# A change to a kernel

A Trainium2 kernel in raw Bass. Each change is traced through the code before it is run; then its result is given, and at the end why.

## The inputs

From the reference program:

~~~python
kernel_name = 'mk_gnn_preln_d4_gnn_r16_dd09b7'
~~~

The reference program's inputs, by name, type and shape:

~~~text
x: float32 [6250, 128]
src: int32 [106250]
dst: int32 [106250]
edge_type_500: int32 [106250]
L0_gnn_rel_emb: float32 [500, 128]
L0_gnn_W_neighbor: float32 [128, 128]
L0_gnn_loop_weight: float32 [128, 128]
L1_gnn_W_in: float32 [128, 256]
L1_gnn_b_in: float32 [256]
L1_gnn_router_W: float32 [3, 512, 8]
L1_gnn_router_b: float32 [3, 8]
L1_gnn_weak_W: float32 [3, 4, 256, 256]
L1_gnn_weak_b: float32 [3, 4, 256]
L1_gnn_strong_W1: float32 [3, 4, 256, 512]
L1_gnn_strong_b1: float32 [3, 4, 512]
L1_gnn_strong_W2: float32 [3, 4, 512, 256]
L1_gnn_strong_b2: float32 [3, 4, 256]
L1_gnn_conf_W: float32 [3, 256, 1]
L1_gnn_conf_b: float32 [3, 1]
L1_gnn_W_out: float32 [256, 128]
L1_gnn_b_out: float32 [128]
L2_gnn_W1: float32 [128, 128]
L2_gnn_b1: float32 [128]
L2_gnn_W2: float32 [128, 1]
L2_gnn_b2: float32 [1]
L2_gnn_W4: float32 [128, 128]
L2_gnn_b4: float32 [128]
L3_gnn_Wl: float32 [3, 128, 128]
L3_gnn_bl: float32 [3, 128]
L3_gnn_Wr: float32 [3, 128, 128]
~~~

## The kernel

This version passes the check below. Parts that the changes do not touch are left out, as marked.

~~~python
import concourse.bass as bass
from concourse import mybir
from contextlib import ExitStack, contextmanager
N = 6250
E = 106250
D = 128
H = 256
RELS = 500
NE = 8
NW = 4
P = 128
GROUP = 4
WIN = 64
RING = 16
HALF = RING // 2
GROUPS = RING // GROUP
TILES = -(-E // P)
STEPS = -(-TILES // RING)
ROW = GROUP * P
SETS = -(-E // (ROW * P))
TCOLS = SETS * P * GROUP
GCOLS = SETS * P
NB = -(-N // P) + 1
SPARE_BLOCK = NB - 1
NPAD = NB * P
SPARE = SPARE_BLOCK * P
# ... lines 27 to 33 left out
LANES = 3
# ... lines 35 to 41 left out
TYPE_COLS = 4 * TINY
# ... lines 43 to 47 left out
L2_EPS = 1e-12
LEAST = 1e-35
FP = mybir.dt.float32
# ... lines 51 to 56 stand in the diff
U32 = mybir.dt.uint32
ALU = mybir.AluOpType
ACT = mybir.ActivationFunctionType
# ... lines 60 to 70 left out
def turns(eng, first, end):
    yield from range(first, end)
class Chain:
    def __init__(self, eng, sem):
        self.eng, self.sem, self.n = eng, sem, 0
# ... lines 76 to 81 left out
        self.sem, self.names = sem, names.split()
# ... lines 83 to 89 left out
        self.eng, self.mine, self.i, self.next = eng, mine, i, 0
    def done(self, name, ins, wait=False):
# ... lines 92 to 101 left out
        self.eng.nop(nofuse=True)
def gnn_kernel(nc, t, out):
    ctx = ExitStack()
    with ctx:
        def sb(name, shape, dt=FP):
            return ctx.enter_context(nc.sbuf_tensor(name, shape, dt))
        def dram(name, shape, dt=FP):
            return nc.dram_tensor(name, shape, dt, kind="Internal").ap()
        bank = [ctx.enter_context(nc.semaphore(f"signal{k}")) for k in range(32)]
        gathered = [ctx.enter_context(nc.semaphore(f"gathered{k}")) for k in range(RING)]
# ... lines 112 to 114 left out
        def sbuf(name, shape, dt=FP):
            uses[0] += 1
            return nc.sbuf_tensor(f"{name}_{uses[0]}", shape, dt)
        def psum(name, shape):
            uses[0] += 1
            return nc.psum_tensor(f"{name}_{uses[0]}", shape, FP)
# ... lines 121 to 124 left out
        rows_yh = dram("rows_yh", [NPAD, YH])
# ... lines 126 to 135 left out
        acc = sb("acc", [P, 2, NPAD])
# ... lines 137 to 141 left out
        win = sb("win", [1, GCOLS], I32)
        more = sb("more", [1, 1], I32)
        step_block = sb("step_block", [1, STEPS], I32)
        tail_start = sb("tail_start", [1, 1], I32)
        iota_row0 = sb("iota_row0", [P, P])
        iota_row = sb("iota_row", [P, WIN])
        iota_col0 = sb("iota_col0", [P, 1])
        iota_col = sb("iota_col", [P, 1])
        ident = sb("ident", [P, P])
        ones = sb("ones", [P, P])
# ... lines 152 to 162 left out
        def setup():
            with ExitStack() as tmp:
                ip = tmp.enter_context(psum("setup_ps", [P, 8, 512]))
                stage = acc[:, :, :].rearrange("p a n -> p (a n)")
# ... lines 167 to 177 left out
                minr = part(STEPS, 1)
                endr = part(NB, 1)
                stepr = part(STEPS, 1)
# ... lines 181 to 190 left out
                with phase(nc, bank, "zeroed", "loaded", "filled", "pool_own", "consts", "own_s", "masked",
# ... lines 192 to 224 left out
                    def _(pool):
                        nc.gpsimd.memset(irow[0][:, cols:TCOLS], 0)
                        nc.gpsimd.memset(irow[2][:, cols:TCOLS], 0).then_inc(zeroed, 1)
                        nc.gpsimd.memset(ident[:, :], 0.0).then_inc(pool_own, 1)
# ... lines 229 to 252 left out
                    def _(dve):
# ... lines 254 to 279 left out
                        own(nc.vector.tensor_reduce(minr, basef[:, 0:STEPS * GROUPS].rearrange("o (s g) -> o s g", g=GROUPS),
                                                    AX.X, ALU.min))
                        own(nc.vector.tensor_tensor(touch, minr.unsqueeze(1).to_broadcast([1, NB, STEPS]),
                                                    endr.unsqueeze(2).to_broadcast([1, NB, STEPS]), ALU.is_le))
                        own(nc.vector.tensor_tensor(touch, touch, stepr.unsqueeze(1).to_broadcast([1, NB, STEPS]), ALU.mult))
# ... lines 285 to 288 left out
                        own(nc.vector.tensor_scalar(mayber, mayber, float(2 * STEPS), 1.0, ALU.mult, ALU.add))
                        own(nc.vector.tensor_scalar(timer, timer, mayber, None, ALU.add))
                        own(nc.vector.tensor_tensor(hit, timer.unsqueeze(1).to_broadcast([1, STEPS, NB]),
                                                    stepr.unsqueeze(2).to_broadcast([1, STEPS, NB]), ALU.is_equal))
# ... lines 293 to 295 left out
                        own(nc.vector.tensor_tensor(hit, hit, br.unsqueeze(1).to_broadcast([1, STEPS, NB]), ALU.mult))
# ... lines 297 to 299 left out
                    def _(pe):
# ... lines 301 to 303 left out
                        for k in range(3):
                            for a in range(SETS):
                                for q in range(GROUP):
                                    c = a * ROW + q * P
                                    nc.tensor.transpose(ip[:, SETS * k + a, q * P:(q + 1) * P], frow[k][:, c:c + P],
                                                        ident[:, :])
                        nc.tensor.transpose(ip[0:SETS, 6, 0:P], least, ident[:, :])
                        nc.tensor.transpose(ip[0:1, 7, 0:P], span, ident[:, :]).then_inc(transposed, 1)
        def first_norm():
            with ExitStack() as tmp:
                st = tmp.enter_context(sbuf("st", [P, NB, 6]))
                mean, var, rstd, shift = (tmp.enter_context(sbuf(f"c{k}", [P, NB]))[:, :] for k in range(4))
                acc_all = acc[:, :, :].rearrange("p a n -> p (a n)")
# ... lines 317 to 321 left out
                with phase(nc, bank, "own_s", "var_s", "root", "scaled", "h_done", "first", "second", "left", "third",
# ... lines 323 to 325 left out
                    def _(dve):
                        own = Chain(dve, own_s)
                        with dve.Fori(0, NB) as b:
                            nc.vector.bn_stats(st[:, bass.ds(b, 1), :], x_nodes[:, bass.ds(b, 1), :]).then_inc(own_s, 1)
                        dve.wait_ge(own_s, NB)
                        own.n = NB
                        m0, v0, m1, v1 = st[:, :, 1], st[:, :, 2], st[:, :, 4], st[:, :, 5]
# ... lines 333 to 352 left out
                    def _(act):
# ... lines 354 to 356 left out
                        for q in range(parts):
                            with act.Fori(q * per, (q + 1) * per) as b:
                                one = bass.ds(b, 1)
# ... lines 360 to 364 left out
                            nc.scalar.copy(cut[:, some, 0, :], h_nodes[:, some, :]).then_inc(first, 1)
                            act.wait_ge(left, q + 1)
                            nc.scalar.copy(cut[:, some, 1, :], r_nodes[:, some, :]).then_inc(second, 1)
# ... lines 368 to 379 left out
        def start_sums():
            with phase(nc, bank, "none") as (block, _sems):
                @block.vector
                def _(dve):
                    nc.vector.memset(acc[:, 0, :], 0.0)
                @block.gpsimd
                def _(pool):
                    nc.gpsimd.memset(acc[:, 1, :], 0.0)
        def first_round():
            with phase(nc, bank, "none") as (block, _sems):
                @block.vector
                def _(dve):
                    nc.vector.tensor_copy(win[0:1, :], win_base[0:1, :])
                    nc.vector.tensor_copy(iota_row[:, :], iota_row0[:, 0:WIN])
                    nc.vector.tensor_copy(iota_col[:, :], iota_col0[:, :])
        def next_round():
            with phase(nc, bank, "none") as (block, _sems):
                @block.vector
                def _(dve):
                    nc.vector.tensor_scalar(iota_row[:, :], iota_row[:, :], float(WIN), None, ALU.add)
                    nc.vector.tensor_scalar(iota_col[:, :], iota_col[:, :], float(WIN), None, ALU.add)
                    nc.vector.tensor_scalar(win[0:1, :], win[0:1, :], WIN, SPARE, ALU.add, ALU.min)
        def edge_pass(table, width, work, edge_net=None, prologue=None):
            first_round()
# ... lines 404 to 414 stand in the diff
                         "small_loaded", "large_loaded", "down_loaded"]
                if edge_net:
                    (w2, b2) = edge_net
                    onehot_t = tmp.enter_context(sbuf("onehot_t", [WIN, 2, HALF * P], B16))
                    relb = tmp.enter_context(sbuf("relb", [WIN, 2, HALF * P]))
                    ywin = tmp.enter_context(sbuf("ywin", [WIN, GROUPS, PARTS * D], B16))
                    hidden = tmp.enter_context(sbuf("hidden", [P, GROUP, D]))
                    dot = tmp.enter_context(sbuf("dot", [P, 2, GROUP]))
# ... lines 423 to 436 stand in the diff
                                per_tile(i, k)
                                for one in due:
                                    while one[1] <= k:
                                        one[1] = next(one[0], RING)
                            for w, _ in due:
                                assert next(w, None) is None, "all of a block's work has its place in the step"
                        def when_due(load):
                            return load if work.LATE and eng is not nc.sync else load()
                        def block_at(i):
                            return eng.value_load(step_block[0:1, bass.ds(i, 1)], min_val=0, max_val=SPARE_BLOCK)
                        if loop == "edges":
                            work.credits(eng)
                            step(0, [])
                            if work.LATE:
                                step(1, [work.part(eng, 0, when_due(lambda: block_at(1)), GROUPS + BANKS_FREE)])
                                for i in turns(eng, 2, STEPS):
                                    works = [work.late_part(eng, i - 2, block_at(i - 1) if eng is nc.sync else None, routed=True),
                                             work.part(eng, i - 1, when_due(lambda: block_at(i)), i * GROUPS + BANKS_FREE)]
                                    step(i, works[::-1] if eng is nc.sync else works)
                                for _ in work.late_part(eng, STEPS - 2, block_at(STEPS - 1) if eng is nc.sync else None):
                                    pass
                            else:
                                def full_step(i, per_tile):
                                    b = None if eng is nc.tensor else when_due(lambda: block_at(i))
                                    step(i, [work.part(eng, i - 1, b, i * GROUPS + BANKS_FREE)], per_tile)
                                for i in turns(eng, 1, STEPS - (1 if per_tile_last else 0)):
# ... lines 463 to 468 stand in the diff
                            work.credits(eng)
                            with eng.Fori(0, LAST + 1 - start) as i:
                                b = nc.s_assert_within(start + i, 0, LAST, skip_runtime_bounds_check_because="i ends at LAST")
                                for _ in work.part(eng, i, when_due(lambda: b), None):
                                    pass
                                if work.LATE:
                                    for _ in work.late_part(eng, i, b):
                                        pass
                    BANKS_FREE = 2
                    @block.gpsimd
                    def _(pool):
                        if loop != "edges":
                            return
                        for i in turns(pool, 0, STEPS):
                            for k in range(RING):
                                h, c = divmod(k, HALF)
                                if c == 0:
                                    pool.wait_ge(idx_ready, i * 2 + (h + 1))
# ... lines 487 to 493 stand in the diff
                    def _(act):
                        def load_rel(i, h):
                            act.wait_ge(onehot_ready, (i - 1) * 2 + (h + 1))
                            load_targets(i, h)
                        def load_targets(i, h):
                            act.dma_start(relb[:, h, :].rearrange("p (g j) -> p g j", j=ROW),
                                          rel_rows[bass.ds(i * GROUPS + h * 2, 2), :].unsqueeze(0).to_broadcast((WIN, 2, ROW))
                                          ).then_inc(sem[f"rel_loaded{h}"], 16)
                        def load_window(i, g):
# ... lines 503 to 508 stand in the diff
                        def tile(i, k):
                            g, q = divmod(k, GROUP)
                            if k % HALF == stage_at:
                                for j in range(k // HALF * HALF, (k // HALF + 1) * HALF):
                                    act.wait_ge(gathered[j], i * 16 + 16)
                                act.nop(nofuse=True)
                                stage(i, k // HALF, (i + 1) * RING + k // HALF * HALF)
                            if edge_net and q == 0:
                                if g % 2 == 0:
                                    load_rel(i + 1, g // 2)
                                load_window(i + (g + 2) // GROUPS, (g + 2) % GROUPS)
# ... lines 520 to 525 stand in the diff
                            if edge_net:
# ... lines 527 to 533 stand in the diff
                                act.wait_ge(sem[f"ywin_loaded{k}"], STEPS * 16 + 16)
                    @block.sync
                    def _(sp):
                        if prologue and loop == "edges":
                            prologue(sp, sem["small_loaded"], sem["large_loaded"], sem["down_loaded"])
                        over(sp, lambda i, k: None)
                    @block.vector
                    def _(dve):
                        def one_hots(i, h):
                            dve.wait_ge(tiles_done, i * RING + HALF * (h + 1))
                            cols = rel[:, bass.ds(i * RING + h * HALF, HALF)].unsqueeze(2).to_broadcast([P, HALF, WIN])
                            places = iota_row[:, :].unsqueeze(1).to_broadcast([P, HALF, WIN])
                            if edge_net:
                                dve.wait_ge(sem[f"rel_loaded{h}"], i * 16 + 16)
                                nc.vector.tensor_scalar(onehot_t[:, h, :], relb[:, h, :], iota_col[0:WIN, 0:1], None,
                                                        ALU.is_equal)
                            nc.vector.tensor_tensor(onehot[:, h, :, :], places, cols, ALU.is_equal).then_inc(onehot_ready, 1)
                        def dots(i, g):
                            n = i * (2 * GROUPS) + 2 * g
                            k = g * GROUP
                            dve.wait_ge(sem["z_done"], i * GROUPS + (g + 1))
                            nc.vector.tensor_tensor(hidden[:, :, :], zt[:, g % 2, :, :], ring[:, k:k + GROUP, 0:D],
# ... lines 556 to 564 left out
                        def tile(i, k, ahead=True):
                            g, q = divmod(k, GROUP)
                            if edge_net and q == 0:
                                dve.wait_ge(sem["weight_done"], i * GROUPS + (g + 1))
                                dve.wait_ge(tiles_done, i * RING + GROUP * (g + 3))
                                j = g * GROUP % HALF
                                nc.vector.tensor_tensor(onehot_w[:, g % 2, :, :], onehot[:, g // 2, j:j + GROUP, :],
                                                        weight[:, g % 2, :].unsqueeze(2).to_broadcast([P, GROUP, WIN]),
                                                        ALU.mult).then_inc(sem["weighted"], 1)
                            if q == 0 and g % 2 == 0:
                                one_hots(i + g // 2, 1 - g // 2)
                            if q < GROUP - 1:
# ... lines 577 to 600 stand in the diff
                    def _(pe):
                        def tile_sum(ap, lhs, rhs, first, last=False):
                            return nc.tensor.matmul(ap, lhs, rhs, start=first, stop=last, skip_group_check=True)
                        def hidden_net(i, k):
# ... lines 605 to 608 left out
                            if q == 0:
                                pe.wait_ge(sem[f"ywin_loaded{g}"], i * 16 + 16)
                            for c in range(PARTS):
                                last = nc.tensor.matmul(zt[:, g % 2, q, :], onehot_t[:, g // 2, (k % HALF) * P:(k % HALF + 1) * P],
# ... lines 613 to 632 stand in the diff
                            if k % HALF == 0:
                                pe.wait_ge(onehot_ready, i * 2 + (k // HALF + 1))
                            if q == 0:
                                pe.wait_ge(added, i * GROUPS + (g + 1))
                            burst = width == H
                            if burst and q < GROUP - 1:
                                return
                            for j in range(k - q if burst else k, k + 1):
                                pe.wait_ge(gathered[j], i * 16 + 16)
                                hot = onehot[:, g // 2, j % HALF, :]
                                for a in range(width // D):
                                    for c in range(PARTS):
                                        lo = c * width + a * D
                                        last = tile_sum(sums[:, g % 2, a * WIN:(a + 1) * WIN], ring[:, j, lo:lo + D],
                                                        hot, j % GROUP == 0 and a == 0 and c == 0, j % GROUP == GROUP - 1)
                            if q == GROUP - 1:
                                last.then_inc(tiles_done, GROUP)
                        if loop == "edges":
                            pe.sem_inc(tiles_done, RING)
                            if edge_net:
# ... lines 653 to 659 stand in the diff
                    with phase(nc, bank, *names, pool_dmas=gathered) as (block, sems):
                        programs(block, sems, "edges")
                    next_round()
                with phase(nc, bank, *names) as (block, sems):
# ... lines 664 to 669 stand in the diff
                self.act = Results(sem["act_result"], self.ACT)
                self.dve = Results(sem["dve_result"], self.DVE)
                self.pe2 = self.act2 = self.dve2 = None
# ... lines 673 to 687 left out
                    eng.sem_inc(self.sem["finished"], 1)
                    eng.sem_inc(self.sem["block_out"], 16)
            def part(self, eng, i, b, added):
# ... lines 691 to 696 stand in the diff
                for e, f in ((nc.tensor, self.late_pe), (nc.scalar, self.late_act), (nc.vector, self.late_dve),
                             (nc.sync, self.late_sp)):
                    if e is eng:
                        yield from (f(eng, Maker(eng, self.results(eng)[1], i), i, b, routed) if e is nc.tensor
# ... lines 701 to 709 left out
            def sums_ready(self, m, added):
                if added is not None:
                    m.eng.wait_ge(self.sem["added"], added)
# ... lines 713 to 729 left out
            def norm_dve(self, m, x, s, at):
                m.done("stats", nc.vector.bn_stats(s[:, 0:6], x), wait=True)
                m.eng.nop(nofuse=True)
                m.done("meanvar", nc.vector.bn_aggr(s[:, 6:8], s[:, 0:6]), wait=True)
                m.done("var_eps", nc.vector.tensor_scalar(s[:, 8:9], s[:, 7:8], LN_EPS, None, ALU.add))
                yield at
                m.need(self.act, "norm_root")
                m.done("rstd", nc.vector.reciprocal(s[:, 10:11], s[:, 9:10]), wait=True)
                m.done("shift", nc.vector.scalar_tensor_tensor(out=s[:, 11:12], in0=s[:, 6:7], scalar=-1.0,
                                                               in1=s[:, 10:11], op0=ALU.mult, op1=ALU.mult))
            def norm_act(self, m, x, s, h, at):
                m.need(self.dve, "var_eps")
                m.done("norm_root", nc.scalar.activation(s[:, 9:10], s[:, 8:9], ACT.Sqrt))
                yield at
                m.need(self.dve, "shift")
                m.done("h_row", nc.scalar.activation(h, x, ACT.Relu, bias=s[:, 11:12], scale=s[:, 10:11]))
        def rows_of(table, b, lo=0, hi=None):
            return table[bass.ds(b * P, P), lo:(hi or table.shape[1])]
        class Layer0(Work):
# ... lines 749 to 754 left out
            def buffers(self, tmp):
                s = {n: tmp.enter_context(sbuf(n, [P, w])) for n, w in
                     (("h", D), ("x", D), ("agg", P), ("deg", P), ("ht", P), ("rdeg", P), ("u", D), ("col", 4),
                      ("st", 12), ("h2", D), ("h2t", P), ("row", H), ("left", H))}
                s["cut"] = tmp.enter_context(sbuf("cut", [P, PARTS, H], B16))
                p = {n: tmp.enter_context(psum(n, [P, 512])) for n in ("pa", "pb", "pc")}
                return s, p
            def on_sp(self, sp, m, i, b, added):
# ... lines 763 to 765 left out
                self.stored(m, [(rdeg_dram[:, bass.ds(b * P, P)], s["rdeg"][:, :])])
# ... lines 767 to 773 left out
                yield RING
            def on_act(self, act, m, i, b, added):
                s, p = self.b
                blk = bass.ds(b * P, P)
                self.sums_ready(m, added)
                nc.scalar.copy(s["agg"][:, :], acc[:, 0, blk])
                m.done("sums_in", nc.scalar.copy(s["deg"][:, :], acc[:, 1, blk]), wait=True)
                m.apart()
                nc.scalar.copy(acc[:, 0, blk], zeros[:, :])
                m.done("cleared", nc.scalar.copy(acc[:, 1, blk], zeros[:, :]))
# ... lines 784 to 787 left out
                yield from self.norm_act(m, s["x"][:, :], s["st"], s["h2"][:, :], 8)
                yield 9
                m.need(self.pe, "h2_t")
                m.done("h2_t_sb", nc.scalar.copy(s["h2t"][:, :], p["pa"][:, 0:P]))
            def on_dve(self, dve, m, i, b, added):
# ... lines 793 to 796 left out
                m.done("deg_sb", nc.vector.tensor_copy(node_deg[:, bass.ds(b, 1)], p["pb"][:, P:P + 1]))
                m.done("deg1", nc.vector.tensor_scalar(col[:, 1:2], p["pb"][:, P:P + 1], 1.0, None, ALU.max), wait=True)
                m.done("rdeg", nc.vector.reciprocal(node_rdeg[:, bass.ds(b, 1)], col[:, 1:2]))
# ... lines 800 to 815 left out
                yield from self.norm_dve(m, s["x"][:, :], s["st"], 8)
# ... lines 817 to 839 left out
        class Layer1(Work):
# ... lines 841 to 1042 left out
            def late_pe(self, pe, m, i, b, routed):
# ... lines 1044 to 1057 left out
                for a in range(2):
                    ins = nc.tensor.transpose(p["misc"][:, a * P:(a + 1) * P], s["row"][:, a * P:(a + 1) * P], ident[:, :])
# ... lines 1060 to 1068 left out
                m.done("h2_t", nc.tensor.transpose(p["misc"][:, 0:P], s["hn"][:, :], ident[:, :]))
# ... lines 1070 to 1072 left out
            def late_sp(self, sp, m, i, b):
# ... lines 1074 to 1091 left out
                yield RING
# ... lines 1093 to 1096 left out
            def late_act(self, act, m, i, b):
# ... lines 1098 to 1102 left out
                m.done("row_t_sb", nc.scalar.copy(s["ht2"][:, :, :], p["misc"][:, 0:H].rearrange("p (a j) -> p a j", j=P)))
                yield 7
                m.need(self.dve2, "var_eps")
                m.done("norm_root", nc.scalar.activation(s["st"][:, 9:10], s["st"][:, 8:9], ACT.Sqrt))
                yield 9
                m.need(self.dve2, "shift")
                m.done("h_row", nc.scalar.activation(s["hn"][:, :], s["x"][:, :], ACT.Relu, bias=s["st"][:, 11:12],
                                                     scale=s["st"][:, 10:11]))
                yield 10
                m.need(self.pe2, "h2_t")
                m.done("h2_t_sb", nc.scalar.copy(s["hnt"][:, :], p["misc"][:, 0:P]))
            def late_dve(self, dve, m, i, b):
# ... lines 1115 to 1130 left out
                x, st = s["x"][:, :], s["st"]
                m.done("stats", nc.vector.bn_stats(st[:, 0:6], x), wait=True)
                dve.nop(nofuse=True)
                m.done("meanvar", nc.vector.bn_aggr(st[:, 6:8], st[:, 0:6]), wait=True)
                m.done("var_eps", nc.vector.tensor_scalar(st[:, 8:9], st[:, 7:8], LN_EPS, None, ALU.add))
                yield 8
                m.need(self.act2, "norm_root")
                m.done("rstd", nc.vector.reciprocal(st[:, 10:11], st[:, 9:10]), wait=True)
                m.done("shift", nc.vector.scalar_tensor_tensor(out=st[:, 11:12], in0=st[:, 6:7], scalar=-1.0,
                                                               in1=st[:, 10:11], op0=ALU.mult, op1=ALU.mult))
                yield 12
                m.need(self.pe2, "h2_w")
                dve.wait_ge(self.sem["block_out"], i * 48 + 16)
                m.done("next_y", nc.vector.tensor_copy(s["yh"][:, 0:D], p["misc"][:, 0:D]))
                m.done("y_b1", nc.vector.tensor_tensor(s["u"][:, :], p["misc"][:, 0:D], self.last["b1"], ALU.add), wait=True)
# ... lines 1146 to 1151 stand in the diff
            def __init__(self, w4, b4):
                self.w4, self.b4 = w4, b4
            def buffers(self, tmp):
                s = {n: tmp.enter_context(sbuf(n, [P, w])) for n, w in
                     (("h", D), ("x", D), ("agg", P), ("wsum", P), ("ht", P), ("u", D), ("v", D), ("col", 1),
                      ("st", 12), ("h2", D), ("left", D))}
                s["cut"] = tmp.enter_context(sbuf("cut", [P, PARTS, D], B16))
                p = {n: tmp.enter_context(psum(n, [P, 512])) for n in ("pa", "pb", "pc")}
                return s, p
            def on_sp(self, sp, m, i, b, added):
                s, _ = self.b
                self.loads(m, [(s["h"][:, :], rows_of(rows_yh, b, D, YH)), (s["x"][:, :], rows_of(x_rows, b))])
# ... lines 1164 to 1166 left out
                self.stored(m, [(rows_of(rows128[0], b), s["h2"][:, :])])
# ... lines 1168 to 1170 left out
                yield RING
            def on_act(self, act, m, i, b, added):
                s, _ = self.b
                blk = bass.ds(b * P, P)
                self.sums_ready(m, added)
                nc.scalar.copy(s["agg"][:, :], acc[:, 0, blk])
                m.done("sums_in", nc.scalar.copy(s["wsum"][0:1, :], acc[0:1, 1, blk]), wait=True)
# ... lines 1178 to 1218 stand in the diff
            stage = acc[:, :, :].rearrange("p a n -> p (a n)")
            src_i, dst_i, type_i = (stage[:, k * TCOLS:(k + 1) * TCOLS].bitcast(I32) for k in range(3))
            fine = TCOLS // FINE
            with ExitStack() as tmp:
                def part(name, shape, dt=FP):
# ... lines 1224 to 1234 left out
                ps = tmp.enter_context(psum("begin_ps", [P, 512]))
# ... lines 1236 to 1314 left out
        def first_layer(block_base, column_of, places, begin, embp, wn, wl, w_in, b_in):
# ... lines 1316 to 1319 left out
            sheets = [flat[:, 0:words].bitcast(F16).rearrange("p (s n) -> p s n", n=HALF_COLS),
                      acc[:, :, :].rearrange("p a n -> p (a n)")[:, 0:words].bitcast(F16).rearrange("p (s n) -> p s n", n=HALF_COLS)]
# ... lines 1322 to 1324 left out
            with ExitStack() as tmp:
                def part(name, shape, dt=FP):
                    return tmp.enter_context(sbuf(name, shape, dt))
                held = part("held", [P, HELD, BATCH, LANES, FIELDS])
                hot = part("hot", [P, 2, LANES, 5, TYPE_COLS], B16)
# ... lines 1330 to 1338 left out
                h2, h2t = h_in, ht
                spare = acc[:, :, :].rearrange("p a n -> p (a n)")[:, words:]
# ... lines 1341 to 1345 left out
                st, mv = part("st", [P, 4, 6]), part("mv", [P, 4, 2])
# ... lines 1347 to 1352 left out
                with phase(nc, bank, *names) as (block, sems):
# ... lines 1354 to 1371 left out
                    def _(sp):
                        def load_edges(b):
                            if b >= HELD:
                                sp.wait_ge(hot_done, BATCH * (b - HELD + 1))
                            for n in range(BATCH):
                                at = sp.value_load(begin[0:1, b * BATCH + n:b * BATCH + n + 1], min_val=0,
                                                   max_val=TCOLS * P - LANES * P)
# ... lines 1379 to 1534 left out
                    def _(pe):
# ... lines 1536 to 1630 left out
                        nc.tensor.matmul(deg_ps[:, 0:1], ones[:, :], total[:, :], start=True, stop=True).then_inc(sem["totalled"], 1)
# ... lines 1632 to 1700 left out
        def far_sums(table, tmp, relations=None):
            ring = tmp.enter_context(sbuf("far_ring", [P, GROUP, PARTS * D], B16))
            hot = tmp.enter_context(sbuf("far_hot", [P, GROUP, WIN], B16))
# ... lines 1704 to 1708 left out
            with ExitStack() as own:
                sums = own.enter_context(psum("far_ps", [P, 512]))
# ... lines 1711 to 1723 left out
                with nc.Fori(0, rounds):
                    with phase(nc, bank, "idx_ready", "hot_ready", "summed", "added", pool_dmas=gathered) as (block, sems):
                        idx_ready, hot_ready, summed, added = sems
# ... lines 1727 to 1729 left out
                        def _(act):
                            act.sem_inc(added, 1)
                            with act.Fori(0, steps(act)) as i:
                                act.wait_ge(added, i + 1)
# ... lines 1734 to 1736 left out
                                nc.scalar.copy(idx[:, 0, :], src_idx[:, bass.ds(i * GROUP, GROUP)]).then_inc(idx_ready, 1)
# ... lines 1738 to 1754 left out
                        def _(dve):
                            with dve.Fori(0, steps(dve)) as i:
                                dve.wait_ge(added, i + 1)
                                cols = rel[:, bass.ds(i * GROUP, GROUP)].unsqueeze(2).to_broadcast([P, GROUP, WIN])
                                places = iota_row[:, :].unsqueeze(1).to_broadcast([P, GROUP, WIN])
                                nc.vector.tensor_tensor(hot[:, :, :], places, cols, ALU.is_equal).then_inc(hot_ready, 1)
                                w = dve.value_load(win[0:1, bass.ds(i, 1)], min_val=0, max_val=SPARE)
                                dve.wait_ge(summed, i + 1)
                                nc.vector.tensor_tensor(acc[:, 0:two, bass.ds(w, WIN)], acc[:, 0:two, bass.ds(w, WIN)],
                                                        sums[:, 0:two * WIN].rearrange("p (a j) -> p a j", j=WIN),
                                                        ALU.add).then_inc(added, 1)
# ... lines 1766 to 1784 left out
        def blocks_again(work):
            with ExitStack() as tmp:
                bufs = work.buffers(tmp)
                names = ["added", "finished", "block_in", "block_out", "pe_result", "act_result", "dve_result"]
                with phase(nc, bank, *names) as (block, sems):
                    work.bind(dict(zip(names, sems)), bufs, False)
                    def over(eng):
                        start = eng.value_load(far[0:1, 2:3], min_val=0, max_val=SPARE_BLOCK)
                        work.credits(eng)
                        with eng.Fori(0, SPARE_BLOCK + 1 - start) as i:
                            b = nc.s_assert_within(start + i, 0, SPARE_BLOCK,
                                                   skip_runtime_bounds_check_because="i ends at SPARE_BLOCK")
                            for _ in work.part(eng, i, b, None):
                                pass
# ... lines 1799 to 1810 left out
        def dense_pass(l, w3, bufs):
# ... lines 1812 to 1822 left out
            with ExitStack() as tmp:
                ps = tmp.enter_context(psum("agg_ps", [P, 2, 512]))
                xt_ps, xw_ps, aw_ps, sq_ps = (tmp.enter_context(psum(n, [P, 512])) for n in ("xt_ps", "xw_ps", "aw_ps", "sq_ps"))
                with phase(nc, bank, *names) as (block, sems):
# ... lines 1827 to 1898 left out
                    def _(act):
                        for g in range(halves + 1):
# ... lines 1901 to 1908 left out
                            if g < halves:
                                act.wait_ge(sem["xt_done"], g + 1)
                                nb = len(blocks_of(g))
                                nc.scalar.copy(xt[:, 0:nb * P], xt_ps[:, 0:nb * P]).then_inc(sem["xt_in"], 1)
# ... lines 1913 to 1988 left out
        def dense_layers(lay, w3):
# ... lines 1990 to 2008 left out
            with phase(nc, bank, "stored") as (block, (stored,)):
# ... lines 2010 to 2013 left out
                def _(sp):
                    sp.dma_start(parts128[1][SPARE:NPAD, :], parts128[0][SPARE:NPAD, :]).then_inc(stored, 16)
# ... lines 2016 to 2210 left out
~~~

## The check

Each version is built for the chip and then run in the instruction-level simulator with its race detector on. The run must end, and the outputs must be finite and agree with the reference within bounds. A version can fail by a data race, a semaphore race, a deadlock, NaN or inf, wrong values, a read of memory that it has not written, or a refusal by the build. The simulator fills memory that was never written with NaN and refuses most reads of bytes that still belong to an earlier tile.

## Change 1, to the kernel above

~~~diff
--- before.py
+++ after.py
@@ -51,6 +51,7 @@
 F16 = mybir.dt.float16
 B16 = mybir.dt.bfloat16
 PARTS = 3
+LAST_GROUP = STEPS * GROUPS - 1
 YH = 2 * D
 FR = mybir.dt.float32r
 I32 = mybir.dt.int32
@@ -404,11 +405,11 @@
             n_sums = 2
             rounds = nc.values_load(more[0:1, 0:1], min_val=0, max_val=NPAD // WIN) + 1
             with ExitStack() as tmp:
-                ring = tmp.enter_context(sbuf("ring", [P, RING, YH], FP) if edge_net
+                ring = tmp.enter_context(sbuf("ring", [P, RING, YH + 1], FP) if edge_net
                                          else sbuf("ring", [P, RING, PARTS * width], B16))
                 onehot = tmp.enter_context(sbuf("onehot", [P, 2, HALF, WIN], FP if edge_net else B16))
                 idx = tmp.enter_context(sbuf("idx", [P, 2, HALF], I32))
-                sums = tmp.enter_context(psum("sums", [P, 2, 512]))
+                sums = tmp.enter_context(psum("sums", [P, 2, 256 if edge_net else 512]))
                 bufs = work.buffers(tmp)
                 names = ["idx_ready", "onehot_ready", "tiles_done", "added", "finished", "block_in", "late_in", "block_out",
                          "pe_result", "act_result", "dve_result", "pe_late", "act_late", "dve_late",
@@ -423,14 +424,16 @@
                     weight = tmp.enter_context(sbuf("weight", [P, 2, GROUP]))
                     onehot_w = tmp.enter_context(sbuf("onehot_w", [P, 2, GROUP, WIN]))
                     zt = tmp.enter_context(psum("zt", [P, 2, GROUP, P]))
+                    by_target = tmp.enter_context(psum("by_target", [WIN, 2, 512]))
+                    held_sums = tmp.enter_context(sbuf("held_sums", [WIN, 2, D + 1]))
                     names += ["rel_loaded0", "rel_loaded1", "z_done", "net_own", "dot_done", "weight_done",
-                              "weighted"] + [f"ywin_loaded{g}" for g in range(GROUPS)]
+                              "weighted", "copied", "turned"] + [f"ywin_loaded{g}" for g in range(GROUPS)]
                 def programs(block, sems, loop):
                     sem = dict(zip(names, sems))
                     tiles_done, added, finished = sem["tiles_done"], sem["added"], sem["finished"]
                     idx_ready, onehot_ready = sem["idx_ready"], sem["onehot_ready"]
                     work.bind(sem, bufs, loop == "edges")
-                    def over(eng, per_tile, per_tile_last=None):
+                    def over(eng, per_tile, per_tile_last=None, flush=None):
                         def step(i, works, per_tile=per_tile):
                             due = [[w, 0] for w in works]
                             for k in range(RING):
@@ -463,6 +466,8 @@
                                     full_step(i, per_tile)
                                 if per_tile_last:
                                     full_step(STEPS - 1, per_tile_last)
+                            if flush:
+                                flush()
                             work.leave(eng, STEPS - 1)
                         else:
                             start = eng.value_load(tail_start[0:1, 0:1], min_val=0, max_val=LAST)
@@ -487,7 +492,7 @@
                                 pool.wait_ge(tiles_done, i * RING + (k + 1))
                                 pool.nop(nofuse=True)
                                 nc.gpsimd.indirect_dma_start(
-                                    ring[:, k, :], None, table,
+                                    ring[:, k, 0:YH] if edge_net else ring[:, k, :], None, table,
                                     bass.IndirectOffsetOnAxis(ap=idx[:, h, c:c + 1].bitcast(U32), axis=0),
                                 ).then_inc(gathered[k], 16)
                     @block.scalar
@@ -503,6 +508,11 @@
                             w = act.value_load(win[0:1, bass.ds(i * GROUPS + g, 1)], min_val=0, max_val=SPARE)
                             act.wait_ge(tiles_done, i * RING + GROUP * (g + 1))
                             act.dma_start(ywin[:, g, :], parts_yb[bass.ds(w, WIN), :]).then_inc(sem[f"ywin_loaded{g}"], 16)
+                        def copy_sums(n):
+                            act.wait_ge(tiles_done, RING + GROUP * (n + 1))
+                            if n >= 2:
+                                act.wait_ge(sem["turned"], n - 1)
+                            nc.scalar.copy(held_sums[:, n % 2, :], by_target[:, n % 2, 0:D + 1]).then_inc(sem["copied"], 1)
                         def stage(i, h, col):
                             nc.scalar.copy(idx[:, h, :], src_idx[:, bass.ds(col, HALF)]).then_inc(idx_ready, 1)
                         stage_at = GROUP
@@ -520,6 +530,8 @@
                                 act.wait_ge(sem["dot_done"], i * GROUPS + (g + 1))
                                 nc.scalar.activation(weight[:, g % 2, :], dot[:, g % 2, :], ACT.Sigmoid,
                                                      bias=b2).then_inc(sem["weight_done"], 1)
+                            if edge_net and q == 1 and i * GROUPS + g >= 1:
+                                copy_sums(i * GROUPS + g - 1)
                         if loop == "edges":
                             for h in range(2):
                                 stage(0, h, h * HALF)
@@ -527,7 +539,7 @@
                                 for k in range(2):
                                     load_targets(0, k)
                                     load_window(0, k)
-                        over(act, tile)
+                        over(act, tile, flush=(lambda: copy_sums(LAST_GROUP)) if edge_net else None)
                         if edge_net and loop == "edges":
                             for k in range(2):
                                 act.wait_ge(sem[f"rel_loaded{k}"], STEPS * 16 + 16)
@@ -577,24 +589,33 @@
                                 return
                             if edge_net and (ahead or g < GROUPS - 1):
                                 dots(i + (g + 1) // GROUPS, (g + 1) % GROUPS)
+                            if edge_net:
+                                if i * GROUPS + g >= 1:
+                                    add_sums(i * GROUPS + g - 1)
+                                return
                             w = dve.value_load(win[0:1, bass.ds(i * GROUPS + g, 1)], min_val=0, max_val=SPARE)
                             dve.wait_ge(tiles_done, i * RING + (GROUP * (g + 1) + RING))
                             dve.wait_ge(added, i * GROUPS + (g + 2))
-                            if edge_net:
-                                nc.vector.tensor_tensor(acc[0:1, 1, bass.ds(w, WIN)], acc[0:1, 1, bass.ds(w, WIN)],
-                                                        sums[0:1, g % 2, WIN:2 * WIN], ALU.add)
-                            n = 1 if edge_net else n_sums
                             nc.vector.tensor_tensor(
-                                acc[:, 0:n, bass.ds(w, WIN)], acc[:, 0:n, bass.ds(w, WIN)],
-                                sums[:, g % 2, 0:n * WIN].rearrange("p (a j) -> p a j", j=WIN),
+                                acc[:, 0:n_sums, bass.ds(w, WIN)], acc[:, 0:n_sums, bass.ds(w, WIN)],
+                                sums[:, g % 2, 0:n_sums * WIN].rearrange("p (a j) -> p a j", j=WIN),
                                 ALU.add).then_inc(added, 1)
+                        def add_sums(n):
+                            w = dve.value_load(win[0:1, bass.ds(n, 1)], min_val=0, max_val=SPARE)
+                            dve.wait_ge(sem["turned"], n + 1)
+                            dve.wait_ge(added, n + 2)
+                            nc.vector.tensor_tensor(acc[0:1, 1, bass.ds(w, WIN)], acc[0:1, 1, bass.ds(w, WIN)],
+                                                    sums[0:1, n % 2, WIN:2 * WIN], ALU.add)
+                            nc.vector.tensor_tensor(acc[:, 0, bass.ds(w, WIN)], acc[:, 0, bass.ds(w, WIN)],
+                                                    sums[:, n % 2, 0:WIN], ALU.add).then_inc(added, 1)
                         if loop == "edges":
                             dve.sem_inc(added, 2)
                             one_hots(0, 0)
                         if edge_net:
                             if loop == "edges":
+                                nc.vector.memset(ring[:, :, YH:YH + 1], 1.0)
                                 dots(0, 0)
-                            over(dve, tile, lambda i, k: tile(i, k, ahead=False))
+                            over(dve, tile, lambda i, k: tile(i, k, ahead=False), lambda: add_sums(LAST_GROUP))
                         else:
                             over(dve, tile)
                     @block.tensor
@@ -613,20 +634,29 @@
                                                         ywin[:, g, c * D:(c + 1) * D], start=(c == 0), stop=(c == PARTS - 1))
                             if q == GROUP - 1:
                                 last.then_inc(sem["z_done"], 1)
+                        def turn_sums(n):
+                            pe.wait_ge(sem["copied"], n + 1)
+                            pe.wait_ge(added, n + 1)
+                            nc.tensor.transpose(sums[:, n % 2, 0:WIN], held_sums[:, n % 2, 0:D], ident[0:WIN, 0:WIN])
+                            nc.tensor.matmul(sums[0:1, n % 2, WIN:2 * WIN], held_sums[:, n % 2, D:D + 1], ident[0:WIN, 0:WIN],
+                                             start=True, stop=True).then_inc(sem["turned"], 1)
                         def net_tile(i, k, ahead=True):
                             g, q = divmod(k, GROUP)
                             if k + GROUP < RING:
                                 hidden_net(i, k + GROUP)
                             elif ahead:
                                 hidden_net(i + 1, k + GROUP - RING)
+                            n = i * GROUPS + g
+                            if q == 2 and n >= 1:
+                                turn_sums(n - 1)
                             if q < GROUP - 1:
                                 return
-                            pe.wait_ge(added, i * GROUPS + (g + 1))
-                            pe.wait_ge(sem["weighted"], i * GROUPS + (g + 1))
+                            if n >= 2:
+                                pe.wait_ge(sem["copied"], n - 1)
+                            pe.wait_ge(sem["weighted"], n + 1)
                             for j in range(GROUP):
-                                hot = onehot_w[:, g % 2, j, :]
-                                tile_sum(sums[:, g % 2, 0:WIN], ring[:, g * GROUP + j, D:YH], hot, j == 0)
-                                last = tile_sum(sums[0:1, g % 2, WIN:2 * WIN], ones[:, 0:1], hot, False, j == GROUP - 1)
+                                last = nc.tensor.matmul(by_target[:, g % 2, 0:D + 1], onehot_w[:, g % 2, j, :],
+                                                        ring[:, g * GROUP + j, D:YH + 1], start=(j == 0), stop=(j == GROUP - 1))
                             last.then_inc(tiles_done, GROUP)
                         def tile(i, k):
                             g, q = divmod(k, GROUP)
@@ -653,7 +683,7 @@
                                 for k in range(GROUP):
                                     hidden_net(0, k)
                         if edge_net:
-                            over(pe, net_tile, lambda i, k: net_tile(i, k, ahead=False))
+                            over(pe, net_tile, lambda i, k: net_tile(i, k, ahead=False), lambda: turn_sums(LAST_GROUP))
                         else:
                             over(pe, tile)
                 with nc.Fori(0, rounds):
@@ -664,6 +694,7 @@
                     programs(block, sems, "blocks")
         class Work:
             LATE = False
+            BEGIN = 0
             def bind(self, sem, bufs, in_pass):
                 self.sem, self.b, self.in_pass = sem, bufs, in_pass
                 self.pe = Results(sem["pe_result"], self.PE)
@@ -691,6 +722,7 @@
                 for e, f in ((nc.tensor, self.on_pe), (nc.scalar, self.on_act), (nc.vector, self.on_dve), (nc.sync, self.on_sp)):
                     if e is eng:
                         if not self.LATE:
+                            yield self.BEGIN
                             eng.wait_ge(self.sem["finished"], i + 1)
                         yield from f(eng, Maker(eng, self.results(eng)[0], i), i, b, added)
             def late_part(self, eng, i, b, routed=False):
@@ -1146,6 +1178,7 @@
                 self.cut_dve(m, s["u"][:, :], s["left"][:, 0:D], [s["cut"][:, c * D:(c + 1) * D] for c in range(PARTS)])
                 m.done("next_h", nc.vector.tensor_copy(s["yh"][:, D:H], s["hn"][:, :]))
         class Layer2(Work):
+            BEGIN = 4
             PE = "agg_t w_col h_t h_w4"
             ACT = "sums_in cleared norm_root h_row"
             DVE = "w_sb h_t_sb part0 part1 part2 new_x " + Work.NORM_DVE + Work.CUT
@@ -1178,41 +1211,41 @@
                 m.apart()
                 nc.scalar.copy(acc[:, 0, blk], zeros[:, :])
                 m.done("cleared", nc.scalar.copy(acc[0:1, 1, blk], zeros[0:1, :]))
-                yield 8
-                yield from self.norm_act(m, s["x"][:, :], s["st"], s["h2"][:, :], 10)
+                yield 10
+                yield from self.norm_act(m, s["x"][:, :], s["st"], s["h2"][:, :], 12)
             def on_dve(self, dve, m, i, b, added):
                 s, p = self.b
-                yield 2
+                yield 6
                 m.need(self.pe, "w_col")
                 m.done("w_sb", nc.vector.tensor_copy(s["col"][:, :], p["pb"][:, P:P + 1]))
-                yield 5
+                yield 7
                 m.need(self.pe, "h_t")
                 m.done("h_t_sb", nc.vector.tensor_copy(s["ht"][:, :], p["pa"][:, 0:P]))
                 self.loaded(m, 2)
                 m.need(self.dve, "w_sb")
                 m.done("part0", nc.vector.scalar_tensor_tensor(out=s["u"][:, :], in0=s["h"][:, :], scalar=s["col"][:, :],
                                                                in1=p["pb"][:, 0:P], op0=ALU.mult, op1=ALU.subtract))
-                yield 7
+                yield 9
                 m.need(self.pe, "h_w4")
                 m.done("part1", nc.vector.tensor_tensor(s["v"][:, :], p["pc"][:, 0:D], self.b4, ALU.add), wait=True)
                 m.done("part2", nc.vector.scalar_tensor_tensor(out=s["v"][:, :], in0=s["v"][:, :],
                                                                scalar=node_deg[:, bass.ds(b, 1)], in1=s["u"][:, :],
                                                                op0=ALU.mult, op1=ALU.add), wait=True)
                 m.done("new_x", nc.vector.tensor_tensor(s["x"][:, :], s["x"][:, :], s["v"][:, :], ALU.add), wait=True)
-                yield from self.norm_dve(m, s["x"][:, :], s["st"], 9)
-                yield 10
+                yield from self.norm_dve(m, s["x"][:, :], s["st"], 11)
+                yield 12
                 m.need(self.act, "h_row")
                 self.cut_dve(m, s["h2"][:, :], s["left"][:, :], [s["cut"][:, c, :] for c in range(PARTS)])
             def on_pe(self, pe, m, i, b, added):
                 s, p = self.b
-                yield 1
+                yield 5
                 m.need(self.act, "sums_in")
                 m.done("agg_t", nc.tensor.transpose(p["pb"][:, 0:P], s["agg"][:, :], ident[:, :]))
                 m.done("w_col", nc.tensor.matmul(p["pb"][:, P:P + 1], s["wsum"][0:1, :], ones[0:1, 0:1], start=True, stop=True))
-                yield 4
+                yield 6
                 self.loaded(m, 2)
                 m.done("h_t", nc.tensor.transpose(p["pa"][:, 0:P], s["h"][:, :], ident[:, :]))
-                yield 6
+                yield 8
                 m.need(self.dve, "h_t_sb")
                 m.done("h_w4", nc.tensor.matmul(p["pc"][:, 0:D], s["ht"][:, :], self.w4, start=True, stop=True))
         def edge_codes(block_base, column_of, places, begin):
~~~

### Trace

1. The hunks in order:
   - `LAST_GROUP` = STEPS * GROUPS - 1. TILES = 831 and STEPS = 52, so it is 207.
   - `ring` rows grow to 257 fp32 with an edge net. `sums` goes from [P,2,512] to [P,2,256].
   - New PSUM `by_target` [64,2,512], new SBUF `held_sums` [64,2,129], new semaphores `copied` and `turned`.
   - `over` gains `flush`.
   - The gather writes `ring[:, k, 0:YH]`.
   - ACT gains `copy_sums`, called at q == 1 and in the flush.
   - DVE gains `add_sums`, one group late, and a memset of ring column YH.
   - PE gains `turn_sums` at q == 2. The group product now goes to `by_target`.
   - `Work.BEGIN` is yielded before the wait on `finished`. Layer2 sets 4 and moves its yields later.

2. Shapes. The product has lhsT `onehot_w[:, g % 2, j, :]` (K=128, M=64) and rhs `ring[:, g * GROUP + j, D:YH + 1]` (129 columns), so the output is 64 x 129 and fits one bank. The transpose takes 64 x 128 with `ident[0:WIN, 0:WIN]` and gives 128 x 64. The second matmul has lhsT 64 x 1 and rhs 64 x 64, so its output is 1 x 64 at partition 0. Its value is the weight sum per target, which the old `ones` product gave. ACT reads PSUM and writes SBUF. All are legal and the arithmetic agrees.

3. Who writes ring column YH? `nc.vector.memset(ring[:, :, YH:YH + 1], 1.0)` runs before `dots(0, 0)`. PE reads the column only after `weighted` >= n+1, which a later DVE instruction raises; the VectorE queue is strict FIFO. The gather fills elements 0..255 only, so it never overwrites the column. Closed.

4. `by_target` slots. Group n writes slot n%2 after `copied` >= n-1, so copy(n-2) has ended. Each slot is 512 fp32, one whole bank, so copy(n-1) reads the other bank. Group 0 and group 1 need no wait. At n=207 the wait is `copied` >= 206, which copy(205) gives. Closed, banks included.

5. `held_sums` slots. copy(n) waits for `turned` >= n-1, which turn(n-2) gives. turn(n) waits for `copied` >= n+1. Both directions are ordered.

6. `sums` values. `added` starts at 2 and add(m) leaves it at m+3. turn(n) waits for `added` >= n+1, so add(n-2) has ended, and the slot n%2 is free. add(n) waits for `turned` >= n+1. By bytes this is right for n=0 (wait 1, value 2), n=4 (wait 5, from add(2)) and n=207 (wait 208, from add(205)).

7. `sums` banks. The shape [P,2,256] in fp32 takes 2 * 256 * 4 = 2048 bytes, one bank for both slots; before, each slot had its own. Does anything keep turn(n) on PE apart from add(n-1) on DVE? The wait in turn(n) reaches only add(n-2). Take n=5: turn(5) writes slot 1 and add(4) reads slot 0 of the same bank, partitions 0-127. The other paths must be searched.

8. Path through ACT. turn(5) needs `copied` >= 6 from copy(5), in ACT's group 6 at q == 1. Before it, at q == 0, ACT waits for `dot_done` >= 7, raised by `dots` of group 6. DVE issues that in its group 5 at q == 3, immediately before `add_sums(4)`. So this path stops one call short of add(4). copy(5) also waits for `tiles_done` >= 16+24 = 40, that is group 5's product, which needs `weighted` >= 6, raised at DVE's group 5 q == 0, also before add(4). Its `turned` >= 4 is turn(3).

9. Path on PE itself. Between group 5's product and turn(5) PE runs `hidden_net` for group 7. Its visible wait is `ywin_loaded`, from an ACT DMA gated by `tiles_done`. Lines 605-608 are left out, but reusing the `zt` slot needs only `dots` of group 5, which precede add(4). The wait `weighted` >= 7, which would follow add(4) in the DVE queue, is at q == 3, after turn(5). No printed line orders the pair.

10. Is this a real conflict and not just a near address? The Trainium skill's PSUM page says two engines on one bank and one 32-partition quadrant at the same time raise an error, even at disjoint columns, and that guarding is by bank. The transpose writes all four quadrants, and add(4) reads `sums[:, n % 2, 0:WIN]` on all four. After `dots` of group 6, DVE goes straight to add(4), while ACT does a Sigmoid and a copy before PE starts turn(5). The time gap is small and nothing guarantees it.

11. Could the single bank also damage values? Each start flag clears only bits, and no accumulation in `sums` spans two instructions, so the data of the other slot survives.

12. PSUM space with Layer2: `sums` 2 KiB, `zt` 4 KiB, `by_target` 4 KiB, `pa`, `pb`, `pc` 6 KiB, in all 16 KiB, exactly eight banks. It fits if nothing outer is held. SBUF grows by 64 + 1032 bytes per partition, which is small.

13. Deadlock. DVE's group n at q == 3 needs turn(n-1), from PE's group n at q == 2. That needs copy(n-1), from ACT's group n at q == 1, which needs `dots` of n, from DVE's group n-1. The chain descends. The three flushes run 207 in the order copy, turn, add. Closed.

14. Layer2's schedule. In step i, block work waits for `added` >= 4i+2, which add(4i-1) gives at DVE k=3. ACT starts its part at k=4 by `yield self.BEGIN`, after copy(4i-1) at k=1. PE 5, DVE 6, PE 6, DVE 7, PE 8, DVE 9, ACT 10, DVE 11, ACT 12, DVE 12 each need an earlier stage, or one at the same k that does not wait back. With BEGIN = 0 the `while one[1] <= k` loop advances at once.

15. Ring and `onehot_w` reuse. Gathers wait for `tiles_done`, raised by the last product that reads the ring. The `onehot_w` write waits for 4(n+3), so group n-2's product is over. Closed.

16. Weighing. Values, counts and the wait graph hold. The one fault is that turn(n) may write the bank of `sums` while add(n-1) reads it. It needs no rare input and is open for almost every group, but a detector that follows only bytes or actual overlap in time could let it through. The forecast is a PSUM bank conflict between the PE transpose and the DVE add.

Verdict before the run: it fails with a data race (chance of passing: 38 in 100).

### Result

The version failed with a data race.

~~~text
PsumBankConflict: PSUM bank conflict (core 0): PE WRITE(sums_178) and the earlier DVE READ(sums_178) both use PSUM bank 0, partitions 0-31, and nothing orders them: the earlier instruction is DVE instruction #7681 and engine PE is only synchronized with DVE instructions through #7679.
Prior Instruction I-122991 : DVE TensorTensor out=[dt.float32@acc_set:R[DVE_tmp_122994][[12800, 128], [1, 64]]] in=[dt.float32@acc_set:R[DVE_tmp_122994][[12800, 128], [1, 64]], dt.float32@sums_178_set:[[512, 128], [1, 64]]] op=AluOpType.add  update:S[signal3]++1
Current Instruction I-132449 :  PE Matmult wait:S[signal3]>=2 out=[dt.float32@sums_178_set+256:[[512, 128], [1, 64]]] in=[dt.float32@ident_set:[[128, 64], [1, 64]], dt.float32@held_sums_203_set+129:[[258, 64], [1, 128]]] start_tensor_calc=True stop_tensor_calc=True is_transpose=True tile_size=(64, 128) tile_position=(0, 0) 
~~~

## Trying a fix

Steps 7 to 10 found this. The `held_sums` offset 129 and `sums` offset 256 mark turn(1), whose wait is `signal3` >= 2. Instruction #7681 is add(0), which raises `added` to 3. `turn_sums(n)` must wait for n + 2, since both `sums` slots share one bank.

~~~diff
--- before.py
+++ after.py
@@ -637,5 +637,5 @@
                         def turn_sums(n):
                             pe.wait_ge(sem["copied"], n + 1)
-                            pe.wait_ge(added, n + 1)
+                            pe.wait_ge(added, n + 2)
                             nc.tensor.transpose(sums[:, n % 2, 0:WIN], held_sums[:, n % 2, 0:D], ident[0:WIN, 0:WIN])
                             nc.tensor.matmul(sums[0:1, n % 2, WIN:2 * WIN], held_sums[:, n % 2, D:D + 1], ident[0:WIN, 0:WIN],
~~~

The wait now covers add(n-1), and add(n) already waits for turn(n), so the bank changes hands in strict turns. For n=0 it asks for 2, the starting value; for n=207 it asks for 209, which add(206) gives. No cycle appears: add(n-1) needs turn(n-1) and stands before turn(n) in the step. PSUM stays at eight banks with Layer2. The remaining risk is a second fault in left-out lines or the moved block schedule. Chance of passing: 85 in 100.

The patched version passed the check.

The run confirms that `added` >= n + 2 orders each turn behind add(n-1) and that no deadlock follows; the patched version was not run on a chip. The patch cures the fault and adds no more order than the shared bank needs. It gives up the overlap of turn(n) with add(n-1), which two banks would have allowed, and keeps the rest of the change.

## Why change 1 failed

The deciding rule comes from the checker's message and the Trainium skill's PSUM page: two engines that use one bank and one 32-partition quadrant need an order, even where their bytes are disjoint. Before the change, `[P, 2, 512]` gave each slot its own bank. By that page a collision raises an error and mostly gives the reader wrong data, so a chip would be harmed whenever the two overlap (not run).

The trace in hindsight. The forecast was right. Step 7 decided it: the slots share a bank and the wait "reaches only add(n-2)". For the reported n = 1 that wait needs no add at all, and step 0 has no block work that could order the pair. The example n = 5 was badly chosen, and steps 9 and 10 are false for it when Layer2 is the block work. In step 1 DVE runs add(4) at k = 7 and then, at the same k, `h_t_sb`. PE needs `h_t_sb` at k = 8, before turn(5) at k = 10, so add(4) has ended. In the same way `sums_in`, needed by PE at k = 5, orders turn(4i) behind add(4i-1) for i of at least 1. Step 16's "almost every group" is therefore too wide: from step 1 on these paths cover two of the four turns in a step. Step 9 also reasoned past left-out lines of `hidden_net`, and the message settles that doubt for the reported pair. Step 16's thought that a detector "could let it through" was a guess, and the checker asked for an order. Step 11 speaks only of flags; an overlapping read itself mostly returns wrong data by the PSUM page. The pass of the patched version bears out the wait as the fault, and agrees with steps 12 and 13 on space and deadlock.

To carry over. When a double-buffered PSUM tile is shrunk so that its slots share a bank, recount the waits of every access against the other slot's accesses on other engines, starting from the semaphore's initial value, and follow the waits of interleaved block work too.
